# A change to a kernel

A Trainium2 kernel in Tile. Each change is traced through the code before it is run; then its result is given, and at the end why.

## The inputs

From the reference program:

~~~python
kernel_name = 'mk_conv_attn_hybrid_d2_conv_nhwc128_b9c9cc'
~~~

The reference program's inputs, by name, type and shape:

~~~text
x: float32 [8, 56, 56, 128]
L0_conv_w_in: float32 [128, 128]
L0_conv_b_in: float32 [128]
L0_conv_dw_w: float32 [128, 1, 3, 3]
L0_conv_dw_b: float32 [128]
L0_conv_bn_g: float32 [128]
L0_conv_bn_b: float32 [128]
L0_conv_bn_m: float32 [128]
L0_conv_bn_v: float32 [128]
L0_conv_w_off: float32 [128, 72]
L0_conv_b_off: float32 [72]
L0_conv_w_msk: float32 [128, 36]
L0_conv_b_msk: float32 [36]
L0_conv_w_out: float32 [128, 128]
L0_conv_b_out: float32 [128]
L0_conv_ln1_g: float32 [128]
L0_conv_ln1_b: float32 [128]
L0_conv_w_fc1: float32 [128, 512]
L0_conv_b_fc1: float32 [512]
L0_conv_w_fc2: float32 [512, 128]
L0_conv_b_fc2: float32 [128]
L0_conv_ln2_g: float32 [128]
L0_conv_ln2_b: float32 [128]
L0_conv_gamma1: float32 [128]
L0_conv_gamma2: float32 [128]
L1_attn_Wq: float32 [128, 128]
L1_attn_Wk: float32 [128, 128]
L1_attn_Wv: float32 [128, 128]
L1_ffn_gate_w: float32 [64, 128]
L1_ffn_gate_b: float32 [64]
L1_ffn_weight1: float32 [64, 129, 512]
L1_ffn_weight2: float32 [64, 513, 128]
~~~

## The kernel

This version passes the check below. Parts that the changes do not touch are left out, as marked.

~~~python
from contextlib import ExitStack
import concourse.bass as bass
import concourse.tile as tile
from concourse import mybir
from concourse.masks import make_causal_mask, make_identity
from concourse._compat import with_exitstack
F32 = mybir.dt.float32
BF16 = mybir.dt.bfloat16
I32 = mybir.dt.int32
U32 = mybir.dt.uint32
AF = mybir.ActivationFunctionType
ALU = mybir.AluOpType
AX = mybir.AxisListType
P = 128
C = 128
HW = 56
T = HW * HW
PW = HW + 2
NPOS = PW * PW
NG = 4
NP = 9
GP = NG * NP
TP = 112
CH = 4 * TP
NCHUNK = T // CH
NT = (T + P - 1) // P
GT = 7
NGRP = (NT + GT - 1) // GT
E = 64
K = 8
DH = 512
EPS = 1e-5
IW = HW + 4
NTAP = 25
W2 = PW + HW
CHR = CH // HW
GB = 3
HELD = 2
NEG = -1e12
def tokens(s):
    return min(GT * P, T - GT * P * s)
def tiles(s):
    return (tokens(s) + P - 1) // P
PE, DVE, ACT, POOL = "PE", "DVE", "ACT", "POOL"
GELU, EXP = "gelu", "exp"
class Need:
    def __init__(self, engine, us, take, give, since, kind):
        self.engine, self.us, self.take, self.give = engine, us, take, give
        self.since, self.kind = since, kind
def need(engine, us, take=None, give=None, since=None, kind=None):
    return Need(engine, us, take, give, since, kind)
@with_exitstack
def local_kernel(ctx, tc, a, out, flag):
    nc = tc.nc
    NB = out.shape[0]
    x = a["x"].rearrange("b h w c -> b (h w) c")
    out = out.rearrange("b h w c -> b (h w) c")
    SCALE = 1.0 / float(HW)
    dram = ctx.enter_context(tc.tile_pool(name="dram", bufs=1, space=bass.MemoryType.DRAM))
    keep = ctx.enter_context(tc.tile_pool(name="keep", bufs=1))
    def indram(name, shape):
        return dram.tile(shape, F32, tag=name, name=name, bufs=1)
# ... lines 63 to 66 left out
    ident = keep.tile([P, P], F32, tag="ident", name="ident")
    make_identity(nc, ident)
    pooledT = keep.tile([P, E, NB], F32, tag="pooledT", name="pooledT")
    at_u = keep.tile([P, NB // 2, K], U32, tag="at_u", name="at_u")
    at_f = keep.tile([P, NB // 2, K], F32, tag="at_f", name="at_f")
    chances = keep.tile([P, NB // 2, K], F32, tag="chances", name="chances")
    late, early = ctx.enter_context(ExitStack()), ctx.enter_context(ExitStack())
    cst = ctx.enter_context(tc.tile_pool(name="cst", bufs=1))
    wk = late.enter_context(tc.tile_pool(name="wk", bufs=1))
    sp = early.enter_context(tc.tile_pool(name="sp", bufs=1, side="right"))
    ps = ctx.enter_context(tc.tile_pool(name="ps", bufs=1, space=bass.MemoryType.PSUM))
    def gen(name):
        return ps.tile([P, 512], F32, tag="ps", name=name, bufs=2)
    def load(name, ap, shape, pool=None, tag=None):
        t = (pool or cst).tile(shape, F32, tag=tag or name, name=name)
        nc.sync.dma_start(t, ap)
        return t
    def col(name):
        return load("c_" + name, a[name].rearrange("(c o) -> c o", o=1), [C, 1])
    small = cst.tile([P, 8], F32, tag="small", name="small")
    def centered(t, n, o):
        nc.vector.tensor_reduce(small[:n, o : o + 1], t, AX.X, ALU.add)
        nc.vector.tensor_scalar_mul(small[:n, o : o + 1], small[:n, o : o + 1], 1.0 / C)
        nc.vector.tensor_scalar(t, t, small[:n, o : o + 1], None, ALU.subtract)
    w_in = load("w_in", a["L0_conv_w_in"], [C, C])
    w_om = cst.tile([C, 3, NP, NG], F32, tag="w_om", name="w_om")
    b_om = cst.tile([P, 3, NP, NG], F32, tag="b_om", name="b_om")
# ... lines 94 to 96 left out
    ):
        raw = sp.tile([P, 3 * GP], F32, tag="xT", name="raw_om", bufs=2)
# ... lines 99 to 114 left out
    three = cst.tile([3, P], BF16, tag="three", name="three")
    nc.vector.memset(three, 1.0)
    def bias(name, o):
        b3 = cst.tile([3, 4, C], BF16, tag="b3" + name, name="b3" + name)
        v = sp.tile([1, C], F32, tag="xT", name="v" + name, bufs=2)
        nc.sync.dma_start(v, a[name].rearrange("(o c) -> o c", o=1))
        centered(v, 1, o)
        for k in range(3):
            part = sp.tile([1, 4, C], BF16, tag="hid", name=f"part{name}{k}")
            nc.vector.tensor_copy(part, v.unsqueeze(1).to_broadcast([1, 4, C]))
            nc.sync.dma_start(b3[k : k + 1], part)
            if k < 2:
                nc.vector.tensor_sub(v, v, part[:, 0, :])
        return b3.rearrange("k t c -> k (t c)")
# ... lines 129 to 138 left out
    shift = cst.tile([C, 1], F32, tag="shift", name="shift")
# ... lines 140 to 148 left out
    eps = cst.tile([P, 1], F32, tag="eps", name="eps")
    nc.vector.memset(eps, EPS)
    half = cst.tile([P, GT], F32, tag="half", name="half")
    nc.vector.memset(half, -0.5)
    whT = []
    for n in ("Wq", "Wk"):
        wt = sp.tile([C, C], F32, tag="xT", name="wt" + n, bufs=2)
        w0 = sp.tile([C, C], F32, tag="xT", name="w0" + n, bufs=2)
# ... lines 157 to 161 left out
        wh = wk.tile([C, C], F32, tag="avs", name="wh" + n, bufs=2)
# ... lines 163 to 166 left out
    wqk = cst.tile([C, C], F32, tag="wqk", name="wqk")
    nc.scalar.copy(wqk, pt[:, :C])
    wv = cst.tile([C, C + 1], F32, tag="wv", name="wv")
    w0 = sp.tile([C, C], F32, tag="xT", name="w0v", bufs=2)
# ... lines 171 to 185 left out
    gwT = cst.tile([C, E], F32, tag="gwT", name="gwT")
# ... lines 187 to 189 left out
    gate_b = cst.tile([P, 1], F32, tag="gate_b", name="gate_b")
    img_off = cst.tile([P, 1], F32, tag="img_off", name="img_off")
# ... lines 192 to 196 left out
    iota = cst.tile([P, NGRP * K], F32, tag="iota", name="iota")
    for i in range(NGRP * K):
        nc.gpsimd.memset(iota[:, i : i + 1], float(i))
    identb = cst.tile([P, P], BF16, tag="identb", name="identb")
    nc.vector.tensor_copy(identb, ident)
    mask = sp.tile([P, P], F32, tag="xT", name="mask", bufs=2)
    make_causal_mask(nc, mask, mask_val=NEG / SCALE)
    maskq = cst.tile([P, P], BF16, tag="maskq", name="maskq")
# ... lines 205 to 207 left out
    maskk = cst.tile([P, P], BF16, tag="maskk", name="maskk")
    nc.scalar.copy(maskk, pt[:, :P])
    b_in = load("b_in", a["L0_conv_b_in"].partition_broadcast(W2), [W2, C])
    zero = sp.tile([P, NTAP * C], F32, tag="g", name="zero", bufs=GB)
    ZW = IW * IW * C // P // 2
# ... lines 213 to 221 left out
    moved = cst.tile([P, NB * NGRP], F32, tag="moved", name="moved")
    rowsT = {}
    XROWS = 2 * CHR + 2
    def rows_tile(b, s):
        if (b, s) not in rowsT:
            xg = sp.tile([C, XROWS, PW], F32, tag="xg", name=f"xg{b}_{s}", bufs=3)
            nc.gpsimd.memset(xg[:, :, 0 : PW : PW - 1], 0.0)
            if s == 0:
                nc.gpsimd.memset(xg[:, 0, :], 0.0)
            if s == NGRP - 1:
                nc.gpsimd.memset(xg[:, CHR + 1, :], 0.0)
            rowsT[b, s] = xg
        return rowsT[b, s]
    xins = {}
    def bring(b, c, at):
        b, c = b + c // NCHUNK, c % NCHUNK
        if b < NB and (b, c) not in xins:
            xin = sp.tile([TP, 4, C], F32, tag="xin", name=f"xin{b}_{c}", bufs=2)
            nc.sync.dma_start(
                xin, x[b, c * CH : (c + 1) * CH, :].rearrange("(t p) d -> p t d", p=TP)
            )
            xins[b, c] = xin, at + 6.0
    def prepare(b, s):
        im = imgs[b % 2].rearrange("(h w) c -> h w c", w=IW)
        for c in range(2 * s, min(2 * s + 2, NCHUNK)):
# ... lines 247 to 259 left out
            xc = sp.tile([C, CH], F32, tag="xc", name=f"xc{b}_{c}")
# ... lines 261 to 275 left out
            st = sp.tile([W2, 4, C], F32, tag="st", name=f"st{b}_{c}", bufs=2)
# ... lines 277 to 286 left out
    def plan(b, s):
# ... lines 288 to 290 left out
        h = sp.tile([C, GT * P], F32, tag="h", name=f"h{b}_{s}")
# ... lines 292 to 306 left out
        om = sp.tile([P, 3, GT, GP], F32, tag="om", name=f"om{b}_{s}")
# ... lines 308 to 325 left out
        red = sp.tile([P, GT, NG], F32, tag="red", name=f"red{b}_{s}")[:, :nt]
# ... lines 327 to 332 left out
        w = sp.tile([P, 2, GT * NP, 3, NG], F32, tag="w", name=f"w{b}_{s}")
# ... lines 334 to 362 left out
        taps = sp.tile([P, GT, 5, 5 * NG], F32, tag="taps", name=f"taps{b}_{s}", bufs=2)
        nc.gpsimd.memset(taps, 0.0)
        for d in range(3):
            yield need(DVE, 0.135 * nt)
            a9 = sp.tile([P, GT * NP, 3 * NG], F32, tag="a9", name=f"a9{b}_{s}_{d}")
# ... lines 368 to 379 left out
    def sample(b, s):
        taps = plans.pop((b, s))
        im = imgs[b % 2]
        ys = sp.tile([P, GT, C], F32, tag="ys", name=f"ys{b}_{s}", bufs=2)
        sampled[b, s] = ys
        last = None
        for lt in range(tiles(s)):
            t0 = (GT * s + lt) * P
            n = min(P, T - t0)
            if lt % 4 == 0:
                m = min(4, tiles(s) - lt)
                yield need(ACT, 0.1 + 0.1 * m)
                tp = ps.tile([P, 4, NTAP * NG], F32, tag="tp", name=f"tp{b}_{s}_{lt}", bufs=1)
# ... lines 393 to 397 left out
            g = sp.tile([P, NTAP * C], F32, tag="g", name=f"g{b}_{s}_{lt}", bufs=GB)
# ... lines 399 to 422 left out
    def banks(nt):
        return [(i0, min(4, nt - i0)) for i0 in range(0, nt, 4)]
    def four(pt, m):
        return pt[:, : m * C].rearrange("p (t c) -> p t c", t=m)
    def power(rs, nt):
        nc.gpsimd.tensor_tensor(rs[:, :nt], rs[:, :nt], half[:, :nt], ALU.pow)
    def add_normed(xT, pb, which, name):
        m, n = pb.shape[1], xT.shape[1]
        yield need(ACT, 0.48 * m)
        ss = sp.tile([P, 4], F32, tag="ss", name="ss" + name, bufs=2)
        sq = sp.tile([P, C], F32, tag="sq", name="sq" + name)
# ... lines 434 to 439 left out
        u = sp.tile([P, 4, C], F32, tag="u", name="u" + name)
# ... lines 441 to 449 left out
    def transposed(o, z, i0, m, n, name):
        yield need(PE, 0.12 * m, take="gen")
        pt = gen("pt" + name)
        for i in range(m):
            w = min(P, n - i * P)
            nc.tensor.transpose(pt[:, i * P : i * P + w], z[:w, i0 + i, :], ident[:w, :w])
        yield need(ACT, 0.15 + 0.00085 * n, give="gen")
        nc.scalar.copy(o, pt[:, :n])
    def project(b, s):
# ... lines 459 to 461 left out
        t = wk.tile([P, GT, C], F32, tag="t", name=f"t{nm}", bufs=5)
# ... lines 463 to 466 left out
        for i0, m in banks(nt):
            n = min(m * P, N - i0 * P)
            r0 = (GT * s + i0) * P
            xT = sp.tile([C, 4 * P], F32, tag="xT", name=f"xT{nm}_{i0}", bufs=2)
            nc.sync.dma_start(xT[:, :n], xTd[b % 2][:, r0 : r0 + n])
            xTs.append(xT)
        for i0, m in banks(nt):
            n = min(m * P, N - i0 * P)
            xT = xTs.pop(0)
            yT = sp.tile([C, 4 * P], F32, tag="yT", name=f"yT{nm}_{i0}")
# ... lines 477 to 480 left out
            py = ps.tile([P, 512], F32, tag="held", name=f"py{nm}_{i0}")
# ... lines 482 to 491 left out
            hid = sp.tile([P, 4, 4 * P], F32, tag="hid", name=f"hid{nm}_{i0}")
# ... lines 493 to 505 left out
            pm = ps.tile([P, 512], F32, tag="held", name=f"pm{nm}_{i0}")
# ... lines 507 to 529 left out
    def moments(t, nt, name):
        st = wk.tile([P, GT, 6], F32, tag="bst" + name[0], name="bst" + name)
        mv = wk.tile([P, GT, 2], F32, tag="bmv" + name[0], name="bmv" + name)
        rs = wk.tile([P, 2, GT], F32, tag="brs" + name[0], name="brs" + name)
# ... lines 534 to 547 left out
    def applied(o, t, rs, nt, c0=0):
        for i in range(nt):
            yield need(ACT, 0.48)
            nc.scalar.activation(
                o[:, i, c0:],
                t[:, i, c0:],
                AF.Identity,
                bias=rs[:, 1, i : i + 1],
                scale=rs[:, 0, i : i + 1],
            )
    zs, zTs, queries, weighted = {}, {}, {}, {}
    def largest(b, s):
# ... lines 560 to 562 left out
        z = wk.tile([P, GT, C], F32, tag="z", name=f"zk{nm}", bufs=5)
# ... lines 564 to 566 left out
        zT = wk.tile([C, GT * P], F32, tag="zT", name=f"zT{nm}", bufs=5)
# ... lines 568 to 571 left out
        qT = wk.tile([C, GT * P], F32, tag="qT", name=f"qT{nm}", bufs=2)
# ... lines 573 to 580 left out
        mx = wk.tile([P, GT, 2 * NGRP], F32, tag="mx", name=f"mx{nm}", bufs=2)
        neg = wk.tile([P, GT], F32, tag="neg", name=f"neg{nm}", bufs=2)
# ... lines 583 to 593 left out
        for seg in segs + [None]:
            ahead = None
            if seg:
                i, j, g, k0, n, w, diagonal = seg
                at = yield need(PE, 0.00172 * n, take="sc", since=there)
                pp = ps.tile([P, 512], F32, tag="sc", name=f"sc{nm}_{i}_{j}", bufs=3)
# ... lines 600 to 636 left out
    def attend(b, s):
# ... lines 638 to 640 left out
        avs = wk.tile([C, GT * P], F32, tag="avs", name=f"avs{nm}", bufs=2)
# ... lines 642 to 647 left out
        for key in keys + [None]:
            ahead = None
            if key:
# ... lines 651 to 658 left out
                pp = ps.tile([P, 512], F32, tag="sc", name=f"st{nm}_{u}_{g}_{j}", bufs=3)
# ... lines 660 to 671 left out
                pe = wk.tile([P, CH], F32, tag="pe", name=f"pe{nm}_{u}_{g}_{j}", bufs=3)
                nc.scalar.activation(pe[:w, :n], pp[:w, :n], AF.Exp, scale=SCALE)
                ahead = key, w, q0, pe, at
            if held:
                (u, g, j, first, last), w, q0, pe, at = held
                if first:
                    av = ps.tile([C, 512], F32, tag="av", name=f"av{nm}_{u}", bufs=1)
# ... lines 679 to 688 left out
    def after(b, s):
# ... lines 690 to 692 left out
        for i0 in range(0, nt, 3):
# ... lines 694 to 698 left out
            rl = wk.tile([P, 3], F32, tag="rl", name=f"rl{nm}_{i0}", bufs=2)
# ... lines 700 to 709 left out
            for i in range(m):
                v = min(P, N - (i0 + i) * P)
                nc.vector.scalar_tensor_tensor(
# ... lines 713 to 715 left out
                    t[:v, i0 + i, :],
                    op0=ALU.mult,
                    op1=ALU.add,
                )
        r0, full = (b % 2) * T + GT * P * s, N // P
# ... lines 721 to 727 left out
        o = wk.tile([P, GT, C], F32, tag="o", name=f"o{nm}")
# ... lines 729 to 737 left out
        lg = wk.tile([P, GT * P], F32, tag="lg", name=f"lg{nm}")
        for i0, m in banks(nt):
            n = min(m * P, N - i0 * P)
            oT = wk.tile([C, 4 * P], F32, tag="oT", name=f"oT{nm}_{i0}")
# ... lines 742 to 749 left out
        if s == 0 and b % 2 == 0:
            chosen[b // 2] = tuple(
                wk.tile([P, w], F32, tag=n, name=f"{n}{b // 2}", bufs=2)
# ... lines 753 to 756 left out
        cu = wk.tile([P, K], U32, tag="cu", name=f"cu{nm}")
# ... lines 758 to 763 left out
        nc.vector.tensor_copy(ci[:, k8], cu[half_])
        nc.vector.tensor_scalar_add(ci[:, k8], ci[:, k8], float((b % 2) * T + GT * P * s))
        yield need(ACT, 0.4 + 0.001 * N, kind=EXP, since=there)
        nc.scalar.activation(
# ... lines 768 to 770 left out
            bias=cn[:, s : s + 1],
            accum_out=cs[:, s : s + 1],
        )
        if b % 2 and s == NGRP - 1:
            yield from gate(b // 2)
    def gate(p):
        cv, ci, cn, cs = chosen.pop(p)
        tv, tu, tf = chances[:, p], at_u[:, p], at_f[:, p]
        gt = wk.tile([P, K + 2], F32, tag="gt", name=f"gt{p}")
        one = wk.tile([P, K, NGRP * K], F32, tag="one", name=f"one{p}")
# ... lines 781 to 785 left out
        nc.vector.tensor_tensor(
            one,
            iota.unsqueeze(1).to_broadcast(shape),
            gt[:, :K].unsqueeze(2).to_broadcast(shape),
            ALU.is_equal,
        )
        nc.vector.tensor_mul(one, one, ci.unsqueeze(1).to_broadcast(shape))
        nc.vector.tensor_reduce(tf, one, AX.X, ALU.add)
        nc.vector.tensor_copy(tu, tf)
        negm, rsum = gt[:, K : K + 1], gt[:, K + 1 :]
        nc.vector.tensor_scalar_mul(negm, tv[:, 0:1], -1.0)
        gx = wk.tile([P, K, C], F32, tag="gx", name=f"gx{p}")
        for k in range(K):
            there = yield need(POOL, 1.1)
            nc.gpsimd.indirect_dma_start(
                out=gx[:, k, :],
                out_offset=None,
                in_=od[p],
                in_offset=bass.IndirectOffsetOnAxis(ap=tu[:, k : k + 1], axis=0),
            )
        yield need(ACT, 0.5, kind=EXP, since=0.0)
# ... lines 807 to 809 left out
        nc.vector.tensor_mul(cn, cn, cs)
        nc.vector.tensor_reduce(rsum, cn, AX.X, ALU.add)
        nc.vector.reciprocal(rsum, rsum)
        nc.vector.tensor_scalar_mul(tv, tv, rsum)
        yield need(DVE, 0.0, since=there + 4.0)
        po = wk.tile([P, C], F32, tag="po", name=f"po{p}")
        for k in range(K):
# ... lines 817 to 819 left out
            else:
                nc.vector.scalar_tensor_tensor(
                    po, gx[:, k, :], tv[:, k : k + 1], po, op0=ALU.mult, op1=ALU.add
                )
        yield need(PE, 0.2, take="gen")
# ... lines 825 to 834 left out
    BEHIND = 1.0
    class Line:
        def __init__(self, make, lag, ready, source):
            self.make, self.ready, self.source, self.lag = make, ready, source, lag
            self.at, self.now, self.next, self.time, self.ended = 0, None, None, 0.0, {}
        def able(self):
            if self.now is None:
                if self.at == len(groups) or not self.ready(self.at):
                    return False
                self.now = self.make(*groups[self.at])
                if self.source:
                    name, of = self.source
                    self.time = max(self.time, lines[name].ended[of(self.at)])
                self.next = next(self.now)
            return not self.next.take or bool(rings[self.next.take])
        def start(self):
            n = self.next
            at = self.time if n.since is None else n.since
            if n.take:
                at = max(at, min(rings[n.take]) + (8.0 if n.take == "g" else 0.0))
            return max(at, free[n.engine])
# ... lines 856 to 875 left out
    def done(name, n):
        return lines[name].at > n
    def beyond(n):
        return n if groups[n][1] == NGRP - 1 else n + 1
    def same(n):
        return n
# ... lines 882 to 908 left out
    order = ("after", "attend", "largest", "project", "sample", "plan", "prepare")
    experts = {}
    def give_up():
        mv = cst.tile([P, 1], F32, tag="mv", name="mv")
# ... lines 913 to 915 left out
        mrow = cst.tile([1, 2], F32, tag="mrow", name="mrow")
# ... lines 917 to 920 left out
        ep = ctx.enter_context(tc.tile_pool(name="ep", bufs=1, side="right", reuse_waits="tile"))
        experts["pool"] = ep
        experts["pooled"] = ep.tile([P, E, 32], F32, tag="pooled", name="pooled")
        nc.gpsimd.memset(experts["pooled"], 0.0)
        for e in range(0, EFIRST, EG):
            weights(e, ep, "w1t", "w2t", EFIRST // EG)
    EG = 2
    EFIRST = 24
    ELATE = 10
    w1, w2 = a["L1_ffn_weight1"], a["L1_ffn_weight2"]
    def weights(e, pool, tag1, tag2, bufs):
        w1t = pool.tile([P, EG, DH], F32, tag=tag1, name=f"w1t{e}", bufs=bufs)
        nc.sync.dma_start(w1t, w1[e : e + EG, :C, :].rearrange("e p h -> p e h"))
        w2t = pool.tile([P, EG, 4, C], F32, tag=tag2, name=f"w2t{e}", bufs=bufs)
        nc.sync.dma_start(
            w2t.rearrange("p e f o -> p e (f o)"),
            w2[e : e + EG, :DH, :].rearrange("e (p f) o -> p e (f o)", f=4),
        )
        for k in range(EG):
            experts[e + k] = w1t[:, k], w2t[:, k]
# ... lines 941 to 949 left out
    fin = ctx.enter_context(tc.tile_pool(name="fin", bufs=1, reuse_waits="tile"))
    homes = [(experts["pool"], "w1t", "w2t", EFIRST // EG)] * (EFIRST // EG)
    homes += [(fin, "w1l", "w2l", ELATE // EG)] * (ELATE // EG)
    coming = EFIRST + ELATE
    for e in range(EFIRST, coming, EG):
        weights(e, *homes[e // EG])
    b1 = fin.tile([P, DH], F32, tag="eh", name="b1", bufs=2)[:E]
    nc.scalar.dma_start(b1, w1[:, C, :])
    b2 = fin.tile([P, C], F32, tag="b2", name="b2")
    for j in range(2):
        nc.scalar.dma_start(b2[j * E : (j + 1) * E, :], w2[:, DH, :])
    b1T = fin.tile([P, 4, E], F32, tag="b1T", name="b1T")
    outT = fin.tile([P, NB, E], F32, tag="outT", name="outT")
# ... lines 963 to 970 left out
    EB = 4
    pooled = experts["pooled"]
    hs, hbs, os_ = {}, {}, {}
    def hidden(q):
        ph = ps.tile([P, 512], F32, tag="sc", name=f"eph{q}", bufs=3)
        for j in range(EB):
            e = EB * q + j
            nc.tensor.matmul(
                ph[32 * j : 32 * j + 32, :], pooled[:, e, :], experts[e][0], start=True, stop=True
            )
        h = fin.tile([P, 512], F32, tag="eh", name=f"eh{q}", bufs=2)
        nc.scalar.copy(h, ph)
        hs[q] = h
    def turned(q):
# ... lines 985 to 988 left out
        hb = fin.tile([P, 4, EB, 32], F32, tag="hb", name=f"hb{q}", bufs=2)
        nc.vector.tensor_add(
            hb,
            pt.rearrange("p (f e b) -> p f e b", f=4, e=EB),
            b1T[:, :, EB * q : EB * (q + 1)].unsqueeze(3).to_broadcast([P, 4, EB, 32]),
        )
        nc.scalar.activation(hb, hb, AF.Gelu)
        hbs[q] = hb
    def outputs(q):
        hb = hbs.pop(q)
        po = ps.tile([P, 512], F32, tag="held", name=f"epo{q}")
# ... lines 1000 to 1008 left out
        o = fin.tile([P, C], F32, tag="eo", name=f"eo{q}", bufs=2)
        nc.vector.tensor_copy(o, po[:, :C])
        os_[q] = o
    def gathered(q):
        pt = ps.tile([P, 512], F32, tag="av", name=f"eot{q}", bufs=1)
        nc.tensor.transpose(pt[:, :P], os_.pop(q), ident)
        nc.vector.tensor_copy(
            outT[:, :, EB * q : EB * (q + 1)].rearrange("o b e -> o e b"),
            pt[:, :P].rearrange("o (e b) -> o e b", e=EB)[:, :, :NB],
        )
    ones = fin.tile([P, P], F32, tag="ones", name="ones")
    nc.vector.memset(ones, 1.0)
    shares, rows = {}, {}
    every = out.rearrange("b t c -> (b t) c")
    def share(p):
        gf = fin.tile([P, K], F32, tag="gf", name=f"gf{p}")
        gu = fin.tile([P, K], U32, tag="gu", name=f"gu{p}", bufs=NB // 2)
        nc.vector.tensor_scalar_add(gf, at_f[:, p], float(2 * p * T))
        nc.vector.tensor_copy(gu, gf)
        r = fin.tile([P, K, C], F32, tag="rows", name=f"rows{p}", bufs=NB // 2)
        for k in range(K):
            nc.gpsimd.indirect_dma_start(
                out=r[:, k, :],
                out_offset=None,
                in_=every,
                in_offset=bass.IndirectOffsetOnAxis(ap=gu[:, k : k + 1], axis=0),
            )
        rows[p] = r, gu
        sh = fin.tile([P, K, P], F32, tag="share", name=f"share{p}", bufs=NB // 2)
        part = fin.tile([P, 4, P], F32, tag="part", name=f"part{p}")
        for k0 in range(0, K, 4):
            pi = ps.tile([P, 4, P], F32, tag="tp", name=f"pi{p}_{k0}", bufs=1)
            for k in range(4):
                d = fin.tile([P, P], F32, tag="diag", name=f"diag{p}_{k0}_{k}")
                nc.vector.tensor_scalar_mul(d, ident, at_f[:, p, k0 + k : k0 + k + 1])
                nc.tensor.matmul(pi[:, k, :], ones, d, start=True, stop=True)
            for k in range(K):
                to = part if k else sh[:, k0 : k0 + 4]
                nc.vector.tensor_scalar(
                    to,
                    pi,
                    at_f[:, p, k : k + 1],
                    chances[:, p, k : k + 1],
                    ALU.is_equal,
                    ALU.mult,
                )
                if k:
                    nc.vector.tensor_add(sh[:, k0 : k0 + 4], sh[:, k0 : k0 + 4], part)
        shares[p] = sh
    NQ = E // EB
# ... lines 1059 to 1074 left out
    for p in range(NB // 2):
# ... lines 1076 to 1079 left out
        oe = fin.tile([P, C], F32, tag="oe", name=f"oe{p}", bufs=2)
        nc.vector.tensor_add(oe, pt[:, :P], b2)
        r, gu = rows[p]
        for k0 in range(0, K, 4):
            pf = ps.tile([P, 4, C], F32, tag="sc", name=f"pf{p}_{k0}", bufs=3)
            for k in range(4):
                nc.tensor.matmul(
                    pf[:, k, :], shares[p][:, k0 + k, :], oe, start=True, stop=True
                )
            nc.vector.tensor_add(r[:, k0 : k0 + 4], r[:, k0 : k0 + 4], pf)
            for k in range(k0, k0 + 4):
                nc.gpsimd.indirect_dma_start(
                    out=every,
                    out_offset=bass.IndirectOffsetOnAxis(ap=gu[:, k : k + 1], axis=0),
                    in_=r[:, k, :],
                    in_offset=None,
                )
@with_exitstack
def general_kernel(ctx, tc, a, pos, steps, gidx, out):
    nc = tc.nc
    NB = out.shape[0]
    x = a["x"].rearrange("b h w c -> b (h w) c")
    out = out.rearrange("b h w c -> b (h w) c")
    SCALE = 1.0 / float(HW)
    dram = ctx.enter_context(tc.tile_pool(name="dram", bufs=2, space=bass.MemoryType.DRAM))
    keep = ctx.enter_context(tc.tile_pool(name="keep", bufs=1))
    tabs = {}
    t2d = [
        dram.tile([2 * T, C], F32, tag=f"t2d{p}", name=f"t2d{p}", bufs=1) for p in range(NB // 2)
    ]
    probd = [
        dram.tile([P, T], F32, tag=f"probd{p}", name=f"probd{p}", bufs=1) for p in range(NB // 2)
    ]
    ident = keep.tile([P, P], F32, tag="ident", name="ident")
    make_identity(nc, ident)
    pooledT = keep.tile([P, E, NB], F32, tag="pooledT", name="pooledT")
    topv = keep.tile([P, NB // 2, K], F32, tag="topv", name="topv")
    main = ctx.enter_context(ExitStack())
    cst = main.enter_context(tc.tile_pool(name="cst", bufs=1))
    wk = main.enter_context(tc.tile_pool(name="wk", bufs=1))
    ps = main.enter_context(tc.tile_pool(name="ps", bufs=4, space=bass.MemoryType.PSUM))
    def gen(name):
        return ps.tile([P, 512], F32, tag="ps", name=name, bufs=4)
    def load(name, ap, shape):
        t = cst.tile(shape, F32, tag=name, name=name)
        nc.sync.dma_start(t, ap)
        return t
    def rows(name):
        return load("r_" + name, a[name].partition_broadcast(TP), [TP, C])
    def col(name):
        return load("c_" + name, a[name].rearrange("(c o) -> c o", o=1), [C, 1])
    w_in = load("w_in", a["L0_conv_w_in"], [C, C])
    w_om = cst.tile([C, 3 * GP], F32, tag="w_om", name="w_om")
# ... lines 1133 to 1139 left out
    wv = load("wv", a["L1_attn_Wv"], [C, C])
    with nc.allow_non_contiguous_dma(reason="a vector of 512"):
        b_fc1 = load("b_fc1", a["L0_conv_b_fc1"].rearrange("(f p) -> p f", p=P), [P, 4])
    b_out = rows("L0_conv_b_out")
    b_fc2 = rows("L0_conv_b_fc2")
    lng, lnb = [], []
    for n in (1, 2):
        g = rows(f"L0_conv_ln{n}_g")
        b = rows(f"L0_conv_ln{n}_b")
        gam = cst.tile([TP, C], F32, tag="gam", name=f"gam{n}")
        nc.sync.dma_start(gam, a[f"L0_conv_gamma{n}"].partition_broadcast(TP))
# ... lines 1151 to 1155 left out
    eps = cst.tile([P, 1], F32, tag="eps", name="eps")
# ... lines 1157 to 1159 left out
    b_off = cst.tile([P, 2 * GP], F32, tag="b_off", name="b_off")
# ... lines 1161 to 1164 left out
    diag = cst.tile([C, NP, C], F32, tag="diag", name="diag")
# ... lines 1166 to 1176 left out
    gwT = cst.tile([C, E], F32, tag="gwT", name="gwT")
# ... lines 1178 to 1180 left out
    gate_b = cst.tile([P, 1], F32, tag="gate_b", name="gate_b")
    img_off = cst.tile([P, 1], F32, tag="img_off", name="img_off")
    for j in range(2):
        nc.sync.dma_start(
            gate_b[j * E : (j + 1) * E], a["L1_ffn_gate_b"].rearrange("(e o) -> e o", o=1)
        )
        nc.vector.memset(img_off[j * E : (j + 1) * E], float(j * T))
    mask = cst.tile([TP, TP], F32, tag="mask", name="mask")
    make_causal_mask(nc, mask, mask_val=NEG / SCALE)
    ones = cst.tile([1, TP], F32, tag="ones", name="ones")
    nc.vector.memset(ones, 1.0)
    SHIFTS = (0, 1, PW, PW + 1)
    NTAB = (NPOS + P - 1) // P
    XL = NPOS + PW + 2
    binb = cst.tile([4, 4 * C], F32, tag="binb", name="binb")
# ... lines 1196 to 1200 left out
    ind = dram.tile([1, XL], F32, tag="ind", name="ind", bufs=1)
    xpads = []
    for j in range(2):
        xp = cst.tile([C, XL], F32, tag=f"xpad{j}", name=f"xpad{j}")
# ... lines 1205 to 1209 left out
    kT = cst.tile([C, T], F32, tag="kT", name="kT")
    vs = cst.tile([TP, 4 * NCHUNK, C + 1], F32, tag="vs", name="vs")
    nc.vector.memset(vs[:, :, C : C + 1], 1.0)
    def table(b):
        xpad = xpads[b % 2]
        x3 = xpad[:, : (PW + 1) * PW].rearrange("c (h w) -> c h w", w=PW)
        tab = dram.tile([NPOS * NG, 4 * 32], F32, tag="tab", name=f"tab{b}")
        tabs[b] = tab
        for c in range(NCHUNK):
            xin = wk.tile([TP, 4, C], F32, tag="xin", name=f"xin{b}_{c}", bufs=2)
# ... lines 1220 to 1231 left out
        for i0 in range(0, NTAB, 4):
            m = min(4 * P, NPOS - i0 * P)
            indt = wk.tile([4, 4 * P], F32, tag="indt", name=f"indt{b}_{i0}", bufs=2)
            for k, s in enumerate(SHIFTS):
                nc.sync.dma_start(indt[k : k + 1, :m], ind[:, i0 * P + s : i0 * P + s + m])
            for i in range(i0, min(i0 + 4, NTAB)):
# ... lines 1238 to 1240 left out
                nc.tensor.matmul(
                    pq[:n, :], indt[:, f0 - i0 * P : f0 - i0 * P + n], binb, start=True, stop=False
                )
                for k, s in enumerate(SHIFTS):
                    nc.tensor.matmul(
                        pq[:n, k * C : (k + 1) * C],
                        xpad[:, f0 + s : f0 + s + n],
                        w_in,
                        start=False,
                        stop=(k == 3),
                    )
                st = wk.tile([P, NG, 4, 32], F32, tag="st", name=f"st{b}_{i}", bufs=2)
# ... lines 1253 to 1260 left out
    def conv(b, s):
        x3 = xpads[b % 2][:, : (PW + 1) * PW].rearrange("c (h w) -> c h w", w=PW)
        h = wk.tile([C, 2 * CH], F32, tag="h", name=f"h{b}_{s}", bufs=2)
# ... lines 1264 to 1281 left out
    def plan(b, s):
        h = hts.pop((b, s))
        nt = min(GT, NT - GT * s)
        xy = wk.tile([P, GT, 2 * GP], F32, tag="xy", name=f"xy{b}_{s}")
        mk = wk.tile([P, GT, GP], F32, tag="mk", name=f"mk{b}_{s}")
        for i0 in range(0, nt, 4):
# ... lines 1288 to 1294 left out
            nc.vector.tensor_add(
                xy[:, i0 : i0 + m, :],
                po3[:, :, : 2 * GP],
                step.unsqueeze(1).to_broadcast([P, m, 2 * GP]),
            )
            xy4 = xy[:, i0 : i0 + m, :].rearrange("p t (k o) -> p t k o", o=2)
            nc.vector.tensor_add(
                xy4, xy4, post[:, g0 : g0 + m, :].unsqueeze(2).to_broadcast([P, m, GP, 2])
            )
            nc.vector.tensor_add(
                mk[:, i0 : i0 + m, :],
                po3[:, :, 2 * GP :],
                b_msk.unsqueeze(1).to_broadcast([P, m, GP]),
            )
        mk3 = mk[:, :nt, :].rearrange("p t (g k) -> p (t g) k", k=NP)
        red = wk.tile([P, GT * NG], F32, tag="red", name=f"red{b}_{s}")
        red = red[:, : nt * NG]
        redb = red.unsqueeze(2).to_broadcast([P, nt * NG, NP])
        nc.vector.tensor_reduce(red, mk3, AX.X, ALU.max)
        nc.vector.tensor_sub(mk3, mk3, redb)
        nc.scalar.activation(mk3, mk3, AF.Exp)
        nc.vector.tensor_reduce(red, mk3, AX.X, ALU.add)
        nc.vector.reciprocal(red, red)
        nc.vector.tensor_mul(mk3, mk3, redb)
        yield 4.0
        n = nt * GP
        xyf = xy[:, :nt, :].rearrange("p t k -> p (t k)")
        nc.vector.tensor_scalar(xyf, xyf, 0.0, float(PW - 1), ALU.max, ALU.min)
        xi = wk.tile([P, GT * GP * 2], I32, tag="xi", name=f"xi{b}_{s}")[:, : 2 * n]
        fl = wk.tile([P, GT * GP * 2], F32, tag="fl", name=f"fl{b}_{s}")[:, : 2 * n]
        w0 = wk.tile([P, GT * GP * 2], F32, tag="w0", name=f"w0{b}_{s}")[:, : 2 * n]
# ... lines 1326 to 1329 left out
        nc.vector.tensor_sub(xyf, xyf, fl)
        nc.vector.tensor_scalar(w0, xyf, -1.0, 1.0, ALU.mult, ALU.add)
        fl2 = fl.rearrange("p (n o) -> p n o", o=2)
        w12 = xyf.rearrange("p (n o) -> p n o", o=2)
        w02 = w0.rearrange("p (n o) -> p n o", o=2)
        idf = wk.tile([P, GT * GP], F32, tag="idf", name=f"idf{b}_{s}")[:, :n]
        idx = wk.tile([P, GT * GP], U32, tag="idx", name=f"idx{b}_{s}", bufs=2)
        nc.vector.scalar_tensor_tensor(
            idf, fl2[:, :, 0], float(NG), gidt[:, :n], op0=ALU.mult, op1=ALU.add
        )
        nc.vector.scalar_tensor_tensor(
            idf, fl2[:, :, 1], float(NG * PW), idf, op0=ALU.mult, op1=ALU.add
        )
        nc.vector.tensor_copy(idx[:, :n], idf)
        yield 4.0
        wt = wk.tile([P, GT * GP, 4], F32, tag="wt", name=f"wt{b}_{s}", bufs=2)
        mkf = mk[:, :nt, :].rearrange("p t k -> p (t k)")
        for dy, wy in enumerate((w02, w12)):
            my = wk.tile([P, GT * GP], F32, tag="my", name=f"my{b}_{s}_{dy}")[:, :n]
# ... lines 1349 to 1353 left out
    def sample(b, s, lt, yT):
        idx, wt = plans[b, s]
        n = min(P, T - (GT * s + lt) * P)
        HP = GP // 2
        y = wk.tile([P, C], F32, tag="y", name=f"y{b}_{s}_{lt}", bufs=2)
        for hf in range(2):
            g = wk.tile([P, HP * C], F32, tag="g", name=f"g{b}_{s}_{lt}_{hf}", bufs=4)
# ... lines 1361 to 1382 left out
    def normalize(o, z, n, w, line, name):
        st = wk.tile([P, K, 6], F32, tag="bst" + line, name="bst" + name)
        mv = wk.tile([P, K, 2], F32, tag="bmv" + line, name="bmv" + name)
        rs = wk.tile([P, K], F32, tag="brs" + line, name="brs" + name)
# ... lines 1387 to 1398 left out
    def transposed(o, z, name):
        pt = gen("pt" + name)
        for i in range(4):
            nc.tensor.transpose(pt[:, i * TP : (i + 1) * TP], z[:, i, :], ident[:TP, :TP])
        nc.scalar.copy(o, pt[:, :CH])
        yield 2.0
    def add_normed(t, z, which, name):
        yield from normalize(z, z, TP, 4, "m", name)
        nc.vector.tensor_mul(z, z, lng[which].unsqueeze(1).to_broadcast([TP, 4, C]))
        nc.vector.tensor_add(t, t, lnb[which].unsqueeze(1).to_broadcast([TP, 4, C]))
        nc.vector.tensor_add(t, t, z)
        yield 2.0
    def four(pt):
        return pt[:TP, :].rearrange("p (t c) -> p t c", t=4)
    HELD = 3
    rest = {}
    def project(b, c, yT):
        nm = f"{b}_{c}"
        t = wk.tile([TP, 4, C], F32, tag="t", name=f"t{nm}", bufs=HELD)
        rest[b, c] = t
        nc.sync.dma_start(t, x[b, c * CH : (c + 1) * CH, :].rearrange("(t p) d -> p t d", p=TP))
        z = wk.tile([TP, 4, C], F32, tag="zm", name=f"z{nm}")
        py = gen(f"py{nm}")
# ... lines 1422 to 1427 left out
        xT = wk.tile([C, CH], F32, tag="xTm", name=f"xT{nm}")
        yield from transposed(xT, t, f"m{nm}")
        hid = wk.tile([P, 4, CH], F32, tag="hid", name=f"hid{nm}")
# ... lines 1431 to 1445 left out
        z = wk.tile([TP, 4, C], F32, tag="zm", name=f"z2{nm}")
# ... lines 1447 to 1450 left out
    def attend(b, c):
        nm = f"{b}_{c}"
        t = rest.pop((b, c))
        z = wk.tile([TP, 4, C], F32, tag="zt", name=f"z3{nm}")
        yield from normalize(z, t, TP, 4, "t", f"c{nm}")
        xT = wk.tile([C, CH], F32, tag="xTt", name=f"xT2{nm}")
        yield from transposed(xT, z, f"n{nm}")
        qT = wk.tile([C, CH], F32, tag="qT", name=f"qT{nm}")
# ... lines 1459 to 1471 left out
        mx = wk.tile([TP, 4, NCHUNK], F32, tag="mx", name=f"mx{nm}")
        for i in range(4):
            for kc in range(c + 1):
                n = CH if kc < c else (i + 1) * TP
                pp = ps.tile([P, 512], F32, tag="sc", name=f"sc{nm}_{i}_{kc}", bufs=2)
# ... lines 1477 to 1489 left out
        neg = wk.tile([TP, 4], F32, tag="neg", name=f"neg{nm}", bufs=2)
# ... lines 1491 to 1500 left out
        nrow = wk.tile([1, CH], F32, tag="nrow", name=f"nrow{nm}")
        nc.scalar.copy(nrow, pr[:1, :CH])
        yield 2.0
        av = ps.tile([TP, 4, 256], F32, tag="av", name=f"av{nm}", bufs=1)
        nk = 4 * c + 4
        def weigh(j):
# ... lines 1507 to 1509 left out
            pp = ps.tile([P, 512], F32, tag="sc", name=f"st{nm}_{j}", bufs=2)
# ... lines 1511 to 1520 left out
            pe = wk.tile([TP, CH], F32, tag="pe", name=f"pe{nm}_{j}", bufs=3)
# ... lines 1522 to 1538 left out
        rl = wk.tile([TP, 4], F32, tag="rl", name=f"rl{nm}", bufs=2)
# ... lines 1540 to 1549 left out
        z = wk.tile([TP, 4, C], F32, tag="zt", name=f"z4{nm}")
        yield from normalize(z, t, TP, 4, "t", f"d{nm}")
        xT = wk.tile([C, CH], F32, tag="xTt", name=f"xT3{nm}")
        yield from transposed(xT, z, f"o{nm}")
        if b % 2 == 0 and c == 0:
            logits[b // 2] = wk.tile([P, T], F32, tag="L", name=f"L{b // 2}")
# ... lines 1556 to 1566 left out
    def gate(p):
        lg = logits.pop(p)
        mx = wk.tile([P, 1], F32, tag="gmx", name=f"gmx{p}")
        sm = wk.tile([P, 1], F32, tag="gsm", name=f"gsm{p}")
# ... lines 1571 to 1577 left out
        ti = wk.tile([P, K], U32, tag="ti", name=f"ti{p}")
        tf = wk.tile([P, K], F32, tag="tf", name=f"tf{p}")
# ... lines 1580 to 1584 left out
        for _ in range(6):
            yield 14.0
        gx = wk.tile([P, GP // 2 * C], F32, tag="g", name=f"gx{p}", bufs=4)
# ... lines 1588 to 1597 left out
        po = wk.tile([P, C], F32, tag="po", name=f"po{p}")
# ... lines 1599 to 1609 left out
    AHEAD = 3
    class Line:
        def __init__(self, pace):
            self.pace, self.credit, self.works = pace, 0.0, []
        def add(self, name, work, after=None):
            self.works.append((name, work, after))
        def step(self):
            got = next(self.works[0][1], None)
            if got is not None:
                self.credit -= got
                return True
            name, _, after = self.works.pop(0)
            if after is not None:
                after()
            return False
        def go(self, part):
            self.credit += self.pace * part
            while self.works and self.credit > 0:
                self.step()
            if not self.works:
                self.credit = 0.0
        def until(self, name):
            while self.works and (name is None or self.works[0][0] <= name):
                self.step()
    prepare, tables, first, second = Line(11.0), Line(3.4), Line(10.5), Line(26.5)
    lines = (second, first, prepare, tables)
    SLICES = 6
    def beside():
        for _ in range(SLICES):
            for line in lines:
                line.go(0.5 / SLICES)
    def project_when_held(b, c, yT):
        second.until(b * NCHUNK + c - HELD)
        yield from project(b, c, yT)
    def add_chunk(n, b, c, yT):
        def after():
            second.add(b * NCHUNK + c, attend(b, c))
            if c == NCHUNK - 1 and b % 2 == 1:
                second.add(b * NCHUNK + c, gate(b // 2))
        first.add(n, project_when_held(b, c, yT), after)
# ... lines 1650 to 1655 left out
    for n, (b, s) in enumerate(groups):
# ... lines 1657 to 1663 left out
        yT = wk.tile([C, 2 * CH], F32, tag="yT", name=f"yT{b}_{s}", bufs=AHEAD)
# ... lines 1665 to 1679 left out
    ep = ctx.enter_context(tc.tile_pool(name="ep", bufs=1))
    eps_ = ctx.enter_context(tc.tile_pool(name="eps", bufs=2, space=bass.MemoryType.PSUM))
    EG = 2
    EB = 8
    w1, w2 = a["L1_ffn_weight1"], a["L1_ffn_weight2"]
    b1 = ep.tile([E, DH], F32, tag="b1", name="b1")
    nc.sync.dma_start(b1, w1[:, C, :])
    b2 = ep.tile([P, C], F32, tag="b2", name="b2")
    for j in range(2):
        nc.sync.dma_start(b2[j * E : (j + 1) * E, :], w2[:, DH, :])
    pt = eps_.tile([P, 512], F32, tag="pb", name="pt_b1")
    for f in range(4):
        nc.tensor.transpose(pt[:, f * E : (f + 1) * E], b1[:, f * P : (f + 1) * P], ident[:E, :E])
    b1T = ep.tile([P, 4, E], F32, tag="b1T", name="b1T")
    nc.scalar.copy(b1T.rearrange("p f e -> p (f e)"), pt[:, : 4 * E])
    outT = ep.tile([P, NB, E], F32, tag="outT", name="outT")
    for e0 in range(0, E, EB):
        ph = eps_.tile([P, EB, 4, NB], F32, tag="ph", name=f"eph{e0}")
        w2s = []
        for e in range(e0, e0 + EB, EG):
            w1t = ep.tile([P, EG, DH], F32, tag="w1t", name=f"w1t{e}", bufs=4)
            nc.sync.dma_start(w1t, w1[e : e + EG, :C, :].rearrange("e p h -> p e h"))
            for k in range(EG):
                w2t = ep.tile([P, 4, C], F32, tag="w2t", name=f"w2t{e + k}", bufs=3 * EB // 2)
# ... lines 1704 to 1713 left out
        hb = ep.tile([P, EB, 4, NB], F32, tag="hb", name=f"hb{e0}", bufs=2)
# ... lines 1715 to 1721 left out
        po = eps_.tile([P, EB, NB], F32, tag="po", name=f"epo{e0}")
# ... lines 1723 to 1728 left out
    for p in range(NB // 2):
        pt = eps_.tile([P, 512], F32, tag="pb", name=f"pt_o{p}")
# ... lines 1731 to 1733 left out
        oe = ep.tile([P, C], F32, tag="oe", name=f"oe{p}", bufs=2)
        nc.vector.tensor_add(oe, pt[:, :P], b2)
        sel = ep.tile([P, T], F32, tag="sel", name=f"sel{p}", bufs=2)
        rest = ep.tile([P, T], F32, tag="rest", name=f"rest{p}", bufs=2)
# ... lines 1738 to 1742 left out
        for j in range(2):
            for c in range(NCHUNK):
                r0 = j * T + c * CH
                t = ep.tile([TP, 4, C], F32, tag="ft", name=f"ft{p}_{j}_{c}", bufs=6)
# ... lines 1747 to 1749 left out
                pf = eps_.tile([P, 512], F32, tag="pb", name=f"pf{p}_{j}_{c}")
# ... lines 1751 to 1764 left out
def conv_attn_hybrid_kernel(ctx, tc, a, pos, steps, gidx, out):
    nc = tc.nc
    top = ctx.enter_context(tc.tile_pool(name="top", bufs=1))
    flag = top.tile([1, 1], I32, tag="flag", name="flag")
    local_kernel(tc, a, out, flag)
    far = nc.values_load(flag, min_val=0, max_val=1)
    with tc.If(far > 0):
        general_kernel(tc, a, pos, steps, gidx, out)
_OUTS = [((8, HW, HW, C), "float32")]
def _places():
    import numpy as np
    token = np.arange(NT * P).reshape(NT, P).T % T
    pos = np.stack([token % HW + 1, token // HW + 1], -1).astype(np.float32)
    point = np.arange(GP) % NP
    steps = np.stack([point // 3 - 1, point % 3 - 1], -1).astype(np.float32)
    group = np.tile(np.arange(GP) // NP, GT).astype(np.float32)
    return pos, steps.reshape(-1), group
def kernel(**inputs):
# ... lines 1783 to 1789 left out
    def given(name, v):
        v = _np.ascontiguousarray(v)
        arrays[f"in_{name}_dram"] = v
        return nc.dram_tensor(
            f"in_{name}_dram", v.shape, _mybir.dt.from_np(v.dtype), kind="ExternalInput"
        ).ap()
# ... lines 1796 to 1798 left out
    outs = [
        nc.dram_tensor(
# ... lines 1801 to 1810 left out
~~~

## The check

Each version is built for the chip and then run in the instruction-level simulator with its race detector on. The run must end, and the outputs must be finite and agree with the reference within bounds. A version can fail by a data race, a semaphore race, a deadlock, NaN or inf, wrong values, a read of memory that it has not written, or a refusal by the build. The simulator fills memory that was never written with NaN and refuses most reads of bytes that still belong to an earlier tile. Tile gives a tile its slot at its first write; tiles of one tag take their slots in the order in which the code first writes them, while other ready work may be reordered; a deadlock over slots is found when the kernel is built. The race detector takes semaphore waits and drains, with what follows from them, as order. Queue order serves between TensorE's matmuls and transposes, except in the row-tile case below; on another engine it does not order a compute instruction's write after an earlier compute instruction's read, whatever the distance. It also counts as data races, when nothing orders them, two engines on one PSUM bank and 32-partition quadrant, reads included; two matmuls from different row tiles of one tiling mode into one bank and quadrant; and two Pool instructions in which different Q7 cores both read or both write the same 16 partitions, the cores being counted from each operand's start partition. A wait on an engine's compute instruction covers its earlier compute instructions. Most reads of SBUF or PSUM bytes last written under another tensor's name are refused, padding included.

## Change 1, to the kernel above

~~~diff
--- before.py
+++ after.py
@@ -1087,13 +1087,18 @@
                     pf[:, k, :], shares[p][:, k0 + k, :], oe, start=True, stop=True
                 )
             nc.vector.tensor_add(r[:, k0 : k0 + 4], r[:, k0 : k0 + 4], pf)
-            for k in range(k0, k0 + 4):
+    done_ = nc.alloc_semaphore("scattered")
+    with tc.tile_critical(no_gpsimd_drain=True):
+        for p in range(NB // 2):
+            r, gu = rows[p]
+            for k in range(K):
                 nc.gpsimd.indirect_dma_start(
                     out=every,
                     out_offset=bass.IndirectOffsetOnAxis(ap=gu[:, k : k + 1], axis=0),
                     in_=r[:, k, :],
                     in_offset=None,
-                )
+                ).then_inc(done_, 16)
+        nc.gpsimd.wait_ge(done_, 16 * K * NB // 2)
 @with_exitstack
 def general_kernel(ctx, tc, a, pos, steps, gidx, out):
     nc = tc.nc
~~~

### Trace

1. The diff, hunk by hunk.
- Inside the `for p` / `for k0` loops the inner `for k in range(k0, k0 + 4)` scatter is removed. What stays there is the `pf` matmuls (tag "sc", bufs=3) and the `tensor_add` into `r`.
- `done_ = nc.alloc_semaphore("scattered")` is new.
- A `tc.tile_critical(no_gpsimd_drain=True)` block is new. It holds NB//2 × K indirect scatters from `rows[p]` into `every`, each with `.then_inc(done_, 16)`.
- `nc.gpsimd.wait_ge(done_, 16 * K * NB // 2)` is new, inside the block, after both loops.

2. Semaphore count. `_OUTS` has shape 8 on the first axis, so NB = 8 and there are 4 pairs; K = 8. Scatters number 4 × 8 = 32, and 32 × 16 = 512. The wait is 16 × 8 × 8 // 2 = 512. After p=0, k=0 the maximum is 16; after p=1, k=7 it is 256; after p=3, k=7 it is 512. Only the complete set meets the single wait, so no partial set passes it. That closes both a hang by count and an ambiguous wait.

3. Are the operands alive and written? `r` has tag "rows", bufs=NB // 2, so 4 slots for 4 pairs. `gu` has bufs=NB // 2, likewise 4. `rows[p] = r, gu` keeps each pair. Each `r` is filled by the gathers in `share(p)` and both halves are updated by `nc.vector.tensor_add(r[:, k0 : k0 + 4], ...)` for k0 = 0 and 4 before the block in program order. No slot is reused, so nothing unwritten or stale is read.

4. Entry into the block. Tile supplies dependencies of a critical section as a unit from the accesses in it: the vector writes of `r` and `gu`, the gathers' reads of `every`, and the earlier writes of `out`. On the printed lines that covers VectorE to Pool for the first scatter. The callers of `share` are in lines left out, but the loop's own `rows[p]` requires them to have been traced earlier.

5. Operand legality. Each scatter keeps `in_=r[:, k, :]` in SBUF, DRAM output, offsets `gu[:, k : k + 1]`, and is issued from Pool, as before. Indirect DMA belongs on GpSimd. The increment is 16, the required multiple. Nothing new is unlawful there.

6. Order among the 32 scatters. Within the block only one wait is printed and it follows all of them. The removed placement was under Tile's tracking, where each scatter's write of `every` is a tracked access against the previous one. Inside the critical section synchronization is the author's. Question: do two scatters write the same DRAM bytes?

7. Indices. `gu` is `at_f[:, p] + 2*p*T`, with at_f the top-8 token numbers per partition, and a partition is one expert of one image: 64 experts × 2 images. Different pairs differ by 2T = 6272 rows, so they are disjoint. Within a pair, one image has 64 × 8 = 512 picks among T = 3136 tokens. Picks of different experts can coincide, at different k.

8. The code itself confirms coincidences. `share` compares `pi`, the broadcast token numbers, with `at_f[:, p, k : k + 1]` for every k by `ALU.is_equal`, so every expert that chose the same token, at whatever rank, adds into the row. That work only exists because token X may sit at rank 0 for one expert and rank 5 for another. Scatter k=0 and scatter k=5 of pair p then both write row X of `every`.

9. Do the values suffer? Each duplicate row carries the original row plus all shares, so competing writes carry equal sums up to rounding. Wrong values are therefore not expected from order.

10. Does queue order serve? The Trainium skill states that two DMAs through the same engine are not ordered, and that nothing orders DMAs across the 16 engines; the completion semaphore is the order available. Scatter k=0 and k=5 both go out from Pool with no wait between them. The write of row X by one and by the other is unordered, DRAM included. The suspicion stands: a write-write race.

11. After the block, `wait_ge(done_, 512)` on Pool covers all scatters before later work such as `general_kernel`. Nothing further fails there. The PSUM tag "sc" loses no reader, since `tensor_add` still evacuates `pf`.

12. Weighing: count, lifetimes and legality close. The remaining fault is overlapping rows written by unordered scatters of one pair, which the equal payload does not excuse for a race detector. The doubt is whether the detector judges indirect DRAM writes of one queue in this way. The forecast is a data race.

Verdict before the run: it fails with a data race (chance of passing: 36 in 100).

### Result

The version failed with a data race.

~~~text
RaceCondition: Single-core race (core 0)
WRITE(out_0_dram) without proper synchronization with prior op WRITE(out_0_dram) that updates scattered to 16, but this WRITE only waited on scattered >= 0. Both are SDMA packets (numbered per (queue, engine) ring, over the whole run, in the order their producers registered them): prior is packet #64 on SWDGE queue 0 (qPoolDynamic) engine 1; current is packet #65 on SWDGE queue 0 (qPoolDynamic) engine 2: different SDMA engines of one queue, and nothing but a waited semaphore orders packets across engines. Remedy: wait the earlier DMA's semaphore before issuing the later one, or keep every pack [cut]
Prior Instruction I-23133 :  PL DMACopy out=[dt.float32@out_0_dram_set:[[128, 25088], [1, 128]]] in=[dt.float32@rows0_22178_set:[[1024, 128], [1, 128]], dt.uint32@gu0_22175_set:[[8, 128], [1, 1]], R[Pool_last_index_23131]] queue=qPoolDynamic mode=Copy oob_is_err=True cce_op=AluOpType.bypass single_packet=False ant_dge_precooked=False  update:S[scattered]+=16
Current Instruction I-23136 :  PL DMACopy out=[dt.float32@out_0_dram_set:[[128, 25088], [1, 128]]] in=[dt.float32@rows0_22178_set+128:[[1024, 128], [1, 128]], dt.uint32@gu0_22175_set+1:[[8, 128], [1, 1]], R[Pool_last_index_23134]] queue=qPoolDynamic mode=Copy oob_is_err=True cce_op=AluOpType.bypass single_packet=False ant_dge_precooked=False  update:S[scattered]+=16
~~~

## Why change 1 failed

Another version passed the same check. Against the failing version (the hunks that bear on the fault; 2 others are left out):

~~~diff
--- before.py
+++ after.py
@@ -1018,11 +1018,14 @@
         )
     ones = fin.tile([P, P], F32, tag="ones", name="ones")
     nc.vector.memset(ones, 1.0)
+    earlier = fin.tile([P, P], F32, tag="earlier", name="earlier")
+    nc.vector.tensor_scalar(earlier, maskq, 0.0, None, ALU.is_equal)
+    nc.vector.tensor_sub(earlier, earlier, ident)
     shares, rows = {}, {}
     every = out.rearrange("b t c -> (b t) c")
     def share(p):
         gf = fin.tile([P, K], F32, tag="gf", name=f"gf{p}")
-        gu = fin.tile([P, K], U32, tag="gu", name=f"gu{p}", bufs=NB // 2)
+        gu = fin.tile([P, K], U32, tag="gu", name=f"gu{p}", bufs=2)
         nc.vector.tensor_scalar_add(gf, at_f[:, p], float(2 * p * T))
         nc.vector.tensor_copy(gu, gf)
         r = fin.tile([P, K, C], F32, tag="rows", name=f"rows{p}", bufs=NB // 2)
@@ -1033,9 +1036,8 @@
                 in_=every,
                 in_offset=bass.IndirectOffsetOnAxis(ap=gu[:, k : k + 1], axis=0),
             )
-        rows[p] = r, gu
+        twice = fin.tile([P, 3, K], F32, tag="twice", name=f"twice{p}", bufs=2)
         sh = fin.tile([P, K, P], F32, tag="share", name=f"share{p}", bufs=NB // 2)
-        part = fin.tile([P, 4, P], F32, tag="part", name=f"part{p}")
         for k0 in range(0, K, 4):
             pi = ps.tile([P, 4, P], F32, tag="tp", name=f"pi{p}_{k0}", bufs=1)
             for k in range(4):
@@ -1043,6 +1045,16 @@
                 nc.vector.tensor_scalar_mul(d, ident, at_f[:, p, k0 + k : k0 + k + 1])
                 nc.tensor.matmul(pi[:, k, :], ones, d, start=True, stop=True)
             for k in range(K):
+                part = fin.tile([P, 4, P], F32, tag="part", name=f"part{p}_{k0}_{k}", bufs=2)
+                nc.vector.scalar_tensor_tensor(
+                    part,
+                    pi,
+                    at_f[:, p, k : k + 1],
+                    earlier.unsqueeze(1).to_broadcast([P, 4, P]),
+                    op0=ALU.is_equal,
+                    op1=ALU.mult,
+                    accum_out=twice[:, k0 // 4, k : k + 1],
+                )
                 to = part if k else sh[:, k0 : k0 + 4]
                 nc.vector.tensor_scalar(
                     to,
@@ -1053,8 +1065,14 @@
                     ALU.mult,
                 )
                 if k:
-                    nc.vector.tensor_add(sh[:, k0 : k0 + 4], sh[:, k0 : k0 + 4], part)
-        shares[p] = sh
+                    nc.gpsimd.tensor_add(sh[:, k0 : k0 + 4], sh[:, k0 : k0 + 4], part)
+        nc.vector.tensor_add(twice[:, 2], twice[:, 0], twice[:, 1])
+        nc.vector.scalar_tensor_tensor(
+            gf, twice[:, 2], float(NB * T), gf, op0=ALU.mult, op1=ALU.add
+        )
+        once = fin.tile([P, K], U32, tag="once", name=f"once{p}", bufs=NB // 2)
+        nc.vector.tensor_copy(once, gf)
+        shares[p], rows[p] = sh, (r, once)
     NQ = E // EB
     for q in range(NQ + 3):
         if q < NQ:
@@ -1090,13 +1108,15 @@
     done_ = nc.alloc_semaphore("scattered")
     with tc.tile_critical(no_gpsimd_drain=True):
         for p in range(NB // 2):
-            r, gu = rows[p]
+            r, once = rows[p]
             for k in range(K):
                 nc.gpsimd.indirect_dma_start(
                     out=every,
-                    out_offset=bass.IndirectOffsetOnAxis(ap=gu[:, k : k + 1], axis=0),
+                    out_offset=bass.IndirectOffsetOnAxis(ap=once[:, k : k + 1], axis=0),
                     in_=r[:, k, :],
                     in_offset=None,
+                    bounds_check=NB * T - 1,
+                    oob_is_err=False,
                 ).then_inc(done_, 16)
         nc.gpsimd.wait_ge(done_, 16 * K * NB // 2)
 @with_exitstack
~~~

The reported pair is in pair 0: I-23133 is k=0 (`rows0`, `gu0`) and I-23136 is k=1 (`rows0`+128, `gu0`+1). Both write `every`, and each only does `.then_inc(done_, 16)`. The only wait, `nc.gpsimd.wait_ge(done_, 16 * K * NB // 2)` (512), stands after all 32 scatters, so the second waited on `scattered >= 0`. Different experts of one image can pick one token at different ranks, and `share` sums exactly such coincidences with `ALU.is_equal`, so both scatters write that row. Their packets ran on SDMA engines 1 and 2.

The deciding rule, in the message and in the Trainium skill, is that only a waited completion semaphore orders packets across engines. The scatters of the kernel before change 1 stood outside any critical section, where Tile tracks the writes of `every` and adds the waits.

The repair counts matches in earlier partitions (`earlier`, `twice`) and adds NB*T = 25088 per match. With `bounds_check=NB * T - 1` and `oob_is_err=False` it drops duplicates, so each row is written once. That cures the race.

On a chip the duplicates carry equal share columns, the same `oe` and a row gathered before any scatter, so the result should not change (not run). Likely only the checker objects.

The trace in hindsight. The forecast was right. Steps 7, 8 and 10 decided it: coinciding picks, confirmed by `share`, and no wait between the scatters. The k=0 and k=5 of step 10 were an example; the message names k=0 and k=1. Step 7 spoke only of different k; two experts can also share a token at one rank, inside one DMA, which the message does not report. Step 6 rested on Tile's usual tracking. The result settles the doubt of step 12: the checker does judge indirect writes on one Pool queue, and step 9's equal payload did not excuse them. That it goes by the rows actually written follows from the repair, which adds no wait between the scatters and passes. No second fault was named.

To carry over. When indirect scatters move into a critical section with a single wait at the end, check whether two of them can name the same destination row; equal data and one queue do not order them for the checker.
